# Reordering the per-slot expert pipeline of the MoE half on the tensor and vector queues, with a shorter gather look-ahead and a later final table look-up

A Trainium2 kernel in raw Bass, reviewed for correctness before it was run.

## The reference

~~~python
import numpy as np
import jax
import jax.numpy as jnp
def _softmax(x, axis=-1):
    return jax.nn.softmax(x, axis=axis)
def _gelu(x):
    return jax.nn.gelu(x, approximate=True)
def _silu(x):
    return jax.nn.silu(x)
def _sigmoid(x):
    return jax.nn.sigmoid(x)
def _layernorm(x, axis=-1, eps=1e-05):
    m = jnp.mean(x, axis=axis, keepdims=True)
    v = jnp.var(x, axis=axis, keepdims=True)
    return (x - m) / jnp.sqrt(v + eps)
def _scatter_add(tgt, idx, src, axis=0):
    return tgt.at[idx].add(src)
def _segment_sum(src, seg, n):
    return jax.ops.segment_sum(src, seg, n)
kernel_name = 'mk_macaron_d1_jaxref_r8_179046'
def setup_inputs(seed: int=0):
    np.random.seed(seed)
    _w = jnp.asarray
    def _L0_attn_setup():
        import jax, jax.numpy as jnp
        import numpy as np
        EPS_FEAT = 1.0 + 0.0001
        EPS_DEN = 1e-06
        def _linear_attention(x, W_qkv, b_qkv, W_out, b_out, num_heads=16):
            B, L, D = x.shape
            H = num_heads
            E = D // H
            qkv = x @ W_qkv + b_qkv
            q, k, v = jnp.split(qkv, 3, axis=-1)
            q = q.reshape(B, L, H, E)
            k = k.reshape(B, L, H, E)
            v = v.reshape(B, L, H, E)
            q = jax.nn.elu(q * E ** (-0.5)) + EPS_FEAT
            k = jax.nn.elu(k) + EPS_FEAT
            qL = jnp.moveaxis(q, 1, 0)
            kL = jnp.moveaxis(k, 1, 0)
            vL = jnp.moveaxis(v, 1, 0)
            kv0 = jnp.zeros((B, H, E, E), dtype=x.dtype)
            ks0 = jnp.zeros((B, H, E), dtype=x.dtype)
            def step(carry, qkv_t):
                kv_s, k_s = carry
                q_t, k_t, v_t = qkv_t
                kv_s = kv_s + jnp.einsum('bhe,bhf->bhef', k_t, v_t)
                k_s = k_s + k_t
                num = jnp.einsum('bhe,bhef->bhf', q_t, kv_s)
                den = jnp.einsum('bhe,bhe->bh', q_t, k_s)[..., None] + EPS_DEN
                return ((kv_s, k_s), num / den)
            _, out = jax.lax.scan(step, (kv0, ks0), (qL, kL, vL))
            out = jnp.moveaxis(out, 0, 1).reshape(B, L, D)
            return out @ W_out + b_out
        key = jax.random.key(seed)
        k1, k2, k3 = jax.random.split(key, 3)
        B, L, D = (4, 512, 128)
        x = jax.random.normal(k1, (B, L, D), dtype=jnp.float32)
        W_qkv = jax.random.normal(k2, (D, 3 * D), dtype=jnp.float32) / np.sqrt(D)
        b_qkv = jnp.zeros((3 * D,), dtype=jnp.float32)
        W_out = jax.random.normal(k3, (D, D), dtype=jnp.float32) / np.sqrt(D)
        b_out = jnp.zeros((D,), dtype=jnp.float32)
        return {'x': x, 'W_qkv': W_qkv, 'b_qkv': b_qkv, 'W_out': W_out, 'b_out': b_out}
    _L0_attn_in = _L0_attn_setup()
    def _L0_ffn_setup():
        import jax, jax.numpy as jnp
        import numpy as np
        E = 64
        K = 6
        CAP = 64
        ROUTE_SCALE = 1.0
        key = jax.random.key(seed)
        ks = jax.random.split(key, 9)
        B, S, D, I = (2, 128, 128, 88)
        SI = 2 * I
        s = 0.02
        return {'x': jax.random.normal(ks[0], (B, S, D), jnp.float32), 'gate_w': jax.random.normal(ks[1], (E, D), jnp.float32) * s, 'gate_b': jnp.zeros((E,), jnp.float32), 'w1': jax.random.normal(ks[2], (E, I, D), jnp.float32) * s, 'w2': jax.random.normal(ks[3], (E, D, I), jnp.float32) * s, 'w3': jax.random.normal(ks[4], (E, I, D), jnp.float32) * s, 'ws1': jax.random.normal(ks[5], (SI, D), jnp.float32) * s, 'ws2': jax.random.normal(ks[6], (D, SI), jnp.float32) * s, 'ws3': jax.random.normal(ks[7], (SI, D), jnp.float32) * s}
    _L0_ffn_in = _L0_ffn_setup()
    _d = {'L0_attn_x': _L0_attn_in['x'], 'L0_attn_W_qkv': _L0_attn_in['W_qkv'], 'L0_attn_b_qkv': _L0_attn_in['b_qkv'], 'L0_attn_W_out': _L0_attn_in['W_out'], 'L0_attn_b_out': _L0_attn_in['b_out'], 'L0_ffn_gate_w': _L0_ffn_in['gate_w'], 'L0_ffn_gate_b': _L0_ffn_in['gate_b'], 'L0_ffn_w1': _L0_ffn_in['w1'], 'L0_ffn_w2': _L0_ffn_in['w2'], 'L0_ffn_w3': _L0_ffn_in['w3'], 'L0_ffn_ws1': _L0_ffn_in['ws1'], 'L0_ffn_ws2': _L0_ffn_in['ws2'], 'L0_ffn_ws3': _L0_ffn_in['ws3']}
    _x0 = _d['L0_attn_x']
    _d['L0_attn_x'] = jax.random.normal(jax.random.fold_in(jax.random.key(seed), 1), (8, 512, 128), dtype=_x0.dtype)
    del _x0
    return _d
def reference(L0_attn_x, L0_attn_W_qkv, L0_attn_b_qkv, L0_attn_W_out, L0_attn_b_out, L0_ffn_gate_w, L0_ffn_gate_b, L0_ffn_w1, L0_ffn_w2, L0_ffn_w3, L0_ffn_ws1, L0_ffn_ws2, L0_ffn_ws3):
    def _L0_attn_ref(x, W_qkv, b_qkv, W_out, b_out):
        import jax, jax.numpy as jnp
        import numpy as np
        EPS_FEAT = 1.0 + 0.0001
        EPS_DEN = 1e-06
        def _linear_attention(x, W_qkv, b_qkv, W_out, b_out, num_heads=16):
            B, L, D = x.shape
            H = num_heads
            E = D // H
            qkv = x @ W_qkv + b_qkv
            q, k, v = jnp.split(qkv, 3, axis=-1)
            q = q.reshape(B, L, H, E)
            k = k.reshape(B, L, H, E)
            v = v.reshape(B, L, H, E)
            q = jax.nn.elu(q * E ** (-0.5)) + EPS_FEAT
            k = jax.nn.elu(k) + EPS_FEAT
            qL = jnp.moveaxis(q, 1, 0)
            kL = jnp.moveaxis(k, 1, 0)
            vL = jnp.moveaxis(v, 1, 0)
            kv0 = jnp.zeros((B, H, E, E), dtype=x.dtype)
            ks0 = jnp.zeros((B, H, E), dtype=x.dtype)
            def step(carry, qkv_t):
                kv_s, k_s = carry
                q_t, k_t, v_t = qkv_t
                kv_s = kv_s + jnp.einsum('bhe,bhf->bhef', k_t, v_t)
                k_s = k_s + k_t
                num = jnp.einsum('bhe,bhef->bhf', q_t, kv_s)
                den = jnp.einsum('bhe,bhe->bh', q_t, k_s)[..., None] + EPS_DEN
                return ((kv_s, k_s), num / den)
            _, out = jax.lax.scan(step, (kv0, ks0), (qL, kL, vL))
            out = jnp.moveaxis(out, 0, 1).reshape(B, L, D)
            return out @ W_out + b_out
        return _linear_attention(x, W_qkv, b_qkv, W_out, b_out)
    def _L0_ffn_ref(x, gate_w, gate_b, w1, w2, w3, ws1, ws2, ws3):
        import jax, jax.numpy as jnp
        import numpy as np
        E = 64
        K = 6
        CAP = 64
        ROUTE_SCALE = 1.0
        shape = x.shape
        D = shape[-1]
        xf = x.reshape(-1, D)
        T = xf.shape[0]
        scores = jax.nn.softmax(xf @ gate_w.T, axis=-1)
        _, idx = jax.lax.top_k(scores + gate_b, K)
        weights = jnp.take_along_axis(scores, idx, axis=1) * ROUTE_SCALE
        flat_e = idx.reshape(-1)
        order = jnp.argsort(flat_e)
        se = flat_e[order]
        counts = jnp.bincount(flat_e, length=E)
        starts = jnp.cumsum(counts) - counts
        pos = jnp.arange(T * K) - starts[se]
        tok = order // K
        xb = jnp.zeros((E, CAP, D), xf.dtype).at[se, pos].set(xf[tok], mode='drop')
        h = jax.nn.silu(jnp.einsum('ecd,eid->eci', xb, w1)) * jnp.einsum('ecd,eid->eci', xb, w3)
        yb = jnp.einsum('eci,edi->ecd', h, w2)
        valid = (pos < CAP).astype(xf.dtype)
        contrib = yb[se, jnp.minimum(pos, CAP - 1)]
        wf = weights.reshape(-1)[order] * valid
        y = jnp.zeros_like(xf).at[tok].add(contrib * wf[:, None])
        z = jax.nn.silu(xf @ ws1.T) * (xf @ ws3.T) @ ws2.T
        return (y + z).reshape(shape)
    x = L0_attn_x
    x = x + 0.5 * _L0_ffn_ref(_layernorm(x, axis=-1), L0_ffn_gate_w, L0_ffn_gate_b, L0_ffn_w1, L0_ffn_w2, L0_ffn_w3, L0_ffn_ws1, L0_ffn_ws2, L0_ffn_ws3)
    x = x + _L0_attn_ref(_layernorm(x, axis=-1), L0_attn_W_qkv, L0_attn_b_qkv, L0_attn_W_out, L0_attn_b_out)
    x = x + 0.5 * _L0_ffn_ref(_layernorm(x, axis=-1), L0_ffn_gate_w, L0_ffn_gate_b, L0_ffn_w1, L0_ffn_w2, L0_ffn_w3, L0_ffn_ws1, L0_ffn_ws2, L0_ffn_ws3)
    return x
_drawn_inputs = setup_inputs
def setup_inputs(seed=0):
    import zlib
    import numpy as np
    out = dict(_drawn_inputs(seed))
    spreads = {'L0_attn_b_qkv': (0.0, 0.1), 'L0_attn_b_out': (0.0, 0.1), 'L0_ffn_gate_b': (0.0, 0.8)}
    factors = {'L0_ffn_gate_w': 8.0,
     'L0_ffn_w1': 8.0,
     'L0_ffn_w2': 8.0,
     'L0_ffn_w3': 8.0,
     'L0_ffn_ws1': 8.0,
     'L0_ffn_ws2': 8.0,
     'L0_ffn_ws3': 8.0}
    for name, (base, spread) in spreads.items():
        noise = np.random.default_rng([zlib.crc32(name.encode()), seed]).standard_normal(out[name].shape)
        drawn = base * np.exp(spread * noise) if base else spread * noise
        out[name] = jnp.asarray(drawn.astype(out[name].dtype))
    for name, factor in factors.items():
        out[name] = (out[name] * factor).astype(out[name].dtype)
    return out
~~~

## The kernel before

This version passed the check below.

Parts that the change does not touch are left out, as marked.

~~~python
from contextlib import ExitStack
import concourse.bass as bass
from concourse import mybir
ALU = mybir.AluOpType
ACT = mybir.ActivationFunctionType
AX = mybir.AxisListType.X
F32 = mybir.dt.float32
BF16 = mybir.dt.bfloat16
I32 = mybir.dt.int32
P = 128
TOPK = 6
CAP = 64
LN_EPS = 1e-5
FEAT_EPS = 1e-4
DEN_EPS = 1e-6
HEADS = 16
CHUNK = 32
def macaron_kernel(nc, x, w_qkv, b_qkv, w_out, b_out, gate_wT, gate_b, w1T, w2T, w3T, ws1T, ws2T, ws3T, out):
    B, L, D = x.shape
    T = B * L
    NI = T // P
    NE = gate_wT.shape[1]
    I = w1T.shape[2]
    NS = NE * CAP // P
    E = D // HEADS
    VW = HEADS * (E + 1)
    HV = VW // 2
    GW = 4 * (E + 1)
    NQ = L // P
    NC = P // CHUNK
    RC = NI + 1
    RWD = D + NE
    RING = 15
    AHEAD = 11
    NQT = 4
    HE = NE // NQT
    QSL = NS // NQT
    NG = 4
    GI = NI // NG
    NSH = NI // 4
    EARLY = 2
    SPREAD, ROW_TURN, MATCH = (4, 10, 18), (5, 11, 19), (6, 11, 19)
    QS = float(E) ** -0.5
    STATES = (0, 1)
    AFTER = ((), (0, 1), (2,), (3,))
    ctx = ExitStack()
    with ctx:
        def sb(name, shape, dt=F32):
            return ctx.enter_context(nc.sbuf_tensor(name, shape, dt))
        def sem(name):
            return ctx.enter_context(nc.semaphore(name))
        rows_d = nc.dram_tensor("rows_d", (T, RWD), F32, kind="Internal").ap()
        planes_d = [nc.dram_tensor(f"planes{f}_d", (2 * T, D), F32, kind="Internal").ap() for f in range(2)]
        attn_d = nc.dram_tensor("attn_d", (T, D), F32, kind="Internal").ap()
        X = sb("X", [P, NI, D])
        A = sb("A", [P, NI, D])
        XT = sb("XT", [P, T])
        Bb = sb("Bb", [P, NE * (2 * NI + 1)])
        Cb = sb("Cb", [P, 2 * NI * (NE + 2)])
        Eb = sb("Eb", [P, NE * NI])
        w1s = sb("w1s", [P, NE, I])
        w3s = sb("w3s", [P, NE, I])
        w2s = sb("w2s", [I, NE, D])
        ring = sb("ring", [P, 6 * P])
        ident = sb("ident", [P, P])
        before = sb("before", [P, P])
        causal = sb("causal", [P, CHUNK])
        own = sb("own", [P, VW])
        chm = sb("chm", [P, NC])
        upto = sb("upto", [P, NC])
        hm = sb("hm", [P, 4])
        c_of_p = sb("c_of_p", [P, 1])
        c32 = sb("c32", [P, 1])
        seg = sb("seg", [P, HE * NI], BF16)
        step_b = sb("step_b", [P, P], BF16)
        next_b = sb("next_b", [P, P], BF16)
        before_b = sb("before_b", [P, P], BF16)
        lo_b = sb("lo_b", [P, NE], BF16)
        plane0 = sb("plane0", [P, NS])
        ones = sb("ones", [CAP, CAP])
        gate_s = sb("gate_s", [P, NE])
        gateb = sb("gateb", [P, NE])
        ws1s = sb("ws1s", [P, 2 * I])
        ws3s = sb("ws3s", [P, 2 * I])
        ws2s = sb("ws2s", [I, 2, D])
        wqkv = sb("wqkv", [P, 3 * D])
        wout = sb("wout", [P, D])
        bq = sb("bq", [P, 3])
        bv = sb("bv", [P, D])
        bo = sb("bo", [P, D])
        st = sb("st", [P, 8, NI])
        top8 = sb("top8", [P, NI, 8])
        sl = sb("sl", [P, 2, NS])
        tok_i = sb("tok_i", [P, NS], I32)
        put_i = sb("put_i", [P, NS], I32)
        eps = sb("eps", [P, 1])
        zeros = sb("zeros", [P, 4 * D])
        PL = sb("PL", [P, NI * D])
        slot_ce = sb("slot_ce", [P, CAP, NE], BF16)
        bn = sb("bn", [P, NI, 6])
        mv = sb("mv", [P, NI, 2])
        A_flat = A[:, :, :].rearrange("p i d -> p (i d)")
        SC = Bb[:, 0:NI * NE].rearrange("p (i e) -> p i e", i=NI)
        G = Bb[:, NI * NE:2 * NI * NE].bitcast(BF16).rearrange("p (h c e) -> p h c e", h=NQT, c=CAP)
        GAT = A_flat[:, 0:RING * RWD].rearrange("p (s w) -> p s w", s=RING)
        DR = A_flat[:, RING * RWD:RING * RWD + NE * RC // 2].bitcast(BF16).rearrange("p (e r) -> p e r", e=NE)
        Y = Bb[:, 0:NS * D].rearrange("p (s d) -> p s d", s=NS)
        BI = Cb[:, 0:NI * (NE + 2)].rearrange("p (i e) -> p i e", i=NI)
        RP = Cb[:, NI * (NE + 2):2 * NI * (NE + 2)].rearrange("p (i e) -> p i e", i=NI)
        EX = Eb[:, :].rearrange("p (i e) -> p i e", i=NI)
        M = Bb[:, NI * NE + 2 * CAP * HE // 2:2 * NI * NE].bitcast(BF16).rearrange("p (e i) -> p e i", e=NE)
        CUM = Eb[:, NE * NI // 2:NE * NI].bitcast(BF16).rearrange("p (e i) -> p e i", e=NE)
        LE = top8[:, :, :].rearrange("p a b -> p (a b)").rearrange("p (s i) -> p s i", i=NI)
        ROWS = Eb[0:CAP, :].rearrange("p (s c) -> p s c", s=NS)
        SAME = Eb[CAP:P, :].rearrange("p (s c) -> p s c", s=NS)
        XBT = [ring[:, k * P:(k + 1) * P] for k in range(2)]
        o = 2 * P
        SG = [ring[0:I, o + k * P:o + (k + 1) * P] for k in range(2)]
        o += 2 * P
        GT = [ring[0:I, o + k * P:o + (k + 1) * P] for k in range(2)]
        SHE = [PL[0:I, 1024 * n:1024 * n + 512] for n in range(2 * EARLY)]
        H3E = [PL[0:I, 1024 * n + 512:1024 * n + 1024] for n in range(2 * EARLY)]
        SH = [Cb[0:I, 512 * k:512 * k + 512] for k in range(2)]
        HSL = [[Cb[0:I, 1024 + 512 * (2 * j + k):1536 + 512 * (2 * j + k)] for k in range(2)] for j in range(2)]
# ... lines 125 to 127 left out
        PR = A_flat[:, 0:4 * L]
        Q4 = A_flat[:, 4 * L:8 * L].rearrange("p (j t) -> p j t", j=4)
        VX = Bb[:, 0:NQ * NC * VW].rearrange("p (q h c f) -> p q h c f", q=NQ, h=HEADS, c=NC)
        o = NQ * NC * VW
        HTB, KT, QT = (Bb[:, o + k * L:o + (k + 1) * L] for k in range(3))
        SW = Cb[:, 0:NQ * NC * GW].rearrange("p (q c v) -> p q c v", q=NQ, c=NC)
        VN = Cb[:, o:o + NQ * VW].rearrange("p (q h f) -> p q h f", q=NQ, h=HEADS)
        EQ, RQ, AT, OO = (Eb[:, k * L:(k + 1) * L] for k in range(4))
        spare = w3s[:, :, :].rearrange("p e i -> p (e i)")
        QI, EK, RK = (spare[:, k * L:(k + 1) * L] for k in range(3))
        KN = spare[:, 4 * L + NQ * VW:4 * L + NQ * VW + NC * L].rearrange("p (c q k) -> p c q k", c=NC, q=NQ)
        AN = ring[:, 0:L].rearrange("p (c k) -> p c k", c=NC)
        bank = [ctx.enter_context(nc.psum_tensor(f"bank{k}", [P, 512], F32)) for k in range(4)]
        upper = ctx.enter_context(nc.psum_tensor("upper", [P, 4, 512], F32))
# ... lines 142 to 150 left out
        group_ready = sem("group_ready")
        w_in = [sem(f"w_in{h}") for h in range(NQT)]
        w3_in = sem("w3_in")
        zero_set = sem("zero_set")
# ... lines 155 to 171 left out
        dr_ps = sem("dr_ps")
        dr_sb = sem("dr_sb")
        table_ready = sem("table_ready")
        look_ps = sem("look_ps")
# ... lines 176 to 195 left out
        PRIMED = 1
# ... lines 197 to 230 left out
        HP = T // 2
        PLANES = (A_flat[:, 0:HP], A_flat[:, HP:T], PL[:, 0:HP], PL[:, HP:T])
        N_SMALL = 12
        SHARED = (1, 6)
        LOOK = (1, 6)
        EARLY_BANKS = ((6, 7), (0, 1))
# ... lines 237 to 251 left out
        def _(sp):
# ... lines 253 to 272 left out
            for f in range(2):
# ... lines 274 to 281 left out
                if f == 0:
                    for h in range(1, NQT):
                        load_experts(h)
                for k in range(2):
# ... lines 286 to 316 left out
        def _(pool):
# ... lines 318 to 366 left out
            for f in range(2):
# ... lines 368 to 392 left out
                for s in range(NS):
                    ahead = min(NS, s + AHEAD)
                    for t in range(fetched, ahead):
                        pool.wait_ge(tokens_ready, NQT * f + t // QSL + 1)
                        n = f * (NS // 8) + t // 8
                        if n:
# ... lines 399 to 418 left out
        def _(act):
# ... lines 420 to 450 left out
            def ffn(f):
# ... lines 452 to 467 left out
                def copy_differences(h):
                    act.wait_ge(dr_ps, NQT * f + h + 1)
                    act.activation(DR[:, HE * h:HE * h + HE, 0:NI], bank[3 + h % 2][:, :].rearrange("p (e i) -> p e i", e=HE),
                                   ACT.Copy).then_inc(dr_sb, 1)
                for h in range(2):
                    copy_differences(h)
# ... lines 474 to 563 left out
        def _(pe):
# ... lines 565 to 572 left out
            def ffn(f):
# ... lines 574 to 588 left out
                def shared_hidden(g, k):
# ... lines 590 to 594 left out
                    else:
                        pe.wait_ge(sh_gated, n)
                        if k == 0:
                            pe.wait_ge(z_added, f * NSH + g)
                            pe.wait_ge(same_ready, NQT * f + (2, 3, 3, 4, 4, 4)[g])
                        banks = SHARED
                    for w, bk in zip((ws1s, ws3s), banks):
                        ins = pe.matmul(bank[bk][0:I, :], w[:, k * I:(k + 1) * I], XT[:, 512 * g:512 * g + 512],
                                        start=True, stop=True)
                    ins.then_inc(sh_ps, 1)
                def shared_out(g):
                    n = f * NSH + g
                    if g == 0:
                        pe.wait_ge(tokens_ready, NQT * (f + 1))
                    pe.wait_ge(sh_gated, hidden_order(f, g, 1) + 1)
                    if n:
                        pe.wait_ge(z_added, n)
                    for i in range(4):
                        for k in range(2):
                            ins = pe.matmul(bank[SHARED[0]][:, i * D:(i + 1) * D], hs(g)[k][:, i * P:(i + 1) * P],
                                            ws2s[:, k, :], start=(k == 0), stop=(k == 1))
                    ins.then_inc(z_ps, 1)
                def differences(h):
                    ex = slice(HE * h, HE * h + HE)
                    pe.wait_ge(scanned, NQT * f + h + 1)
                    pe.matmul(bank[7][:, HE * h:HE * h + HE], before_b[:, :], CUM[:, ex, NI - 1], start=True, stop=True).then_inc(lo_ps, 1)
                    if h >= 2:
                        pe.wait_ge(dr_sb, NQT * f + h - 1)
                    bk = bank[3 + h % 2][:, :].rearrange("p (e i) -> p e i", e=HE)
                    pe.matmul(bk, step_b[:, :], CUM[:, ex, :], start=True, stop=False)
                    pe.matmul(bk, next_b[:, :], CUM[:, ex, NI - 1:NI].broadcast_to([P, HE, NI]), start=False, stop=True).then_inc(dr_ps, 1)
                def look_up(h):
                    pe.wait_ge(table_ready, NQT * f + h + 1)
                    pe.wait_ge(dr_sb, NQT * f + h + 1)
                    if h >= 2:
                        pe.wait_ge(tokens_ready, NQT * f + h - 1)
                    if h == 3:
                        pe.wait_ge(same_ready, NQT * f + 1)
                    for j in range(HE):
                        k, q = j % 2, j // 2
                        ins = pe.matmul(bank[LOOK[h % 2]][CAP * k:CAP * k + CAP, q * RC:(q + 1) * RC],
                                        G[:, h, :, j], DR[:, HE * h + j, :], start=True, stop=True)
                    ins.then_inc(look_ps, 1)
                for g in range(NSH - EARLY, NSH):
                    for k in range(2):
                        shared_hidden(g, k)
                pe.wait_ge(sh_silu, 2 * (f * NSH + EARLY))
                pe.wait_ge(cast_done, 1)
                for h in range(2):
                    differences(h)
                    look_up(h)
                if f:
                    pe.wait_ge(w3_in, 16)
                def xb_turn(s):
                    pe.wait_ge(gathered[s % 8], 16 * (f * (NS // 8) + s // 8 + 1))
                    if s >= 2:
                        pe.wait_ge(xbT_sb, f * NS + s - 1)
                    pe.transpose(bank[(0, 5)[s % 2]][:, 0:P], GAT[:, s % RING, 0:D], ident[:, :]).then_inc(xbT_ps, 1)
                def hidden(s):
                    if f == 0 and s % QSL == 0:
                        pe.wait_ge(w_in[s // QSL], 48)
                    pe.wait_ge(xbT_sb, f * NS + s + 1)
                    if s >= 2:
                        pe.wait_ge(gated, f * NS + s - 1)
                    for w, off in ((w1s, 0), (w3s, P)):
                        for k in range(2):
                            cols = slice(off + CAP * k, off + CAP * k + CAP)
                            ins = pe.matmul(bank[2 + s % 2][0:I, cols], w[:, 2 * s + k, :],
                                            XBT[s % 2][:, CAP * k:CAP * k + CAP], start=True, stop=True)
                    ins.then_inc(h_ps, 1)
                def token_rows(h):
                    pe.wait_ge(rows_set, NQT * f + h + 1)
                    if NQT * f + h:
                        pe.wait_ge(same_ready, NQT * f + h)
                    ss = slice(QSL * h, QSL * h + QSL)
                    pe.matmul(bank[LOOK[1]][CAP:P, :], ones[:, :], ROWS[:, ss, :].rearrange("p s c -> p (s c)"),
                              start=True, stop=True).then_inc(rows_ps, 1)
                def merge(s):
                    if s % QSL == 0:
                        pe.wait_ge(same_ready, NQT * f + s // QSL + 1)
                    pe.wait_ge(weighed, f * NS + s + 1)
                    pe.matmul(bank[(4, 7)[s % 2]][0:CAP, D:2 * D], SAME[:, s, :], Y[CAP:P, s, :], start=True, stop=True)\
                        .then_inc(merged, 1)
                def expert_out(s):
                    pe.wait_ge(gated, f * NS + s + 1)
                    if s >= 2:
                        pe.wait_ge(y_sb, f * NS + s - 1)
                    for k in range(2):
                        ins = pe.matmul(bank[(4, 7)[s % 2]][CAP * k:CAP * k + CAP, 0:D], GT[s % 2][:, CAP * k:CAP * k + CAP],
                                        w2s[:, 2 * s + k, :], start=True, stop=True)
                    ins.then_inc(y_ps, 1)
                for s in range(NS + 3):
                    if s < NS:
                        xb_turn(s)
                    if s >= 3:
                        merge(s - 3)
                    if 1 <= s <= NS:
                        hidden(s - 1)
                    if s == 2:
                        pe.wait_ge(dr_sb, NQT * (f + 1))
                    if 2 <= s < NS + 2:
                        expert_out(s - 2)
                    if s in ROW_TURN:
                        token_rows(1 + ROW_TURN.index(s))
                    if s == 0:
                        differences(2)
                        look_up(2)
                        token_rows(0)
                    elif s == 1:
                        differences(3)
                    elif s == 2:
                        look_up(3)
                    part = shared_part(s)
                    if part and part[1] < 2:
                        shared_hidden(*part)
                    elif part:
                        shared_out(part[0])
            ffn(0)
            for g in range(NSH):
                xT(1, g)
            pe.wait_ge(xT_sb, 2 * NSH)
            for s in (v_ps, sc_ps, kv_ps, o_ps):
                pe.sem_inc(s, PRIMED)
            def project(b):
                pe.wait_ge(hTb_sb, b + 1)
                if not (isinstance(b, int) and b == 0):
                    pe.wait_ge(kv_sb, PRIMED + NQ * (b - 1))
                    pe.wait_ge(q_read, 2 * b)
                    pe.wait_ge(v_ready, b)
                    pe.wait_ge(k_read, 2 * b)
                pe.matmul(bank[0][:, :], wqkv[:, 0:D], HTB, start=True, stop=True).then_inc(qT_ps, 1)
                pe.matmul(bank[1][:, :], wqkv[:, D:2 * D], HTB, start=True, stop=True).then_inc(kT_ps, 1)
                for q in range(NQ):
                    ins = pe.matmul(bank[2][:, q * D:(q + 1) * D], HTB[:, q * P:(q + 1) * P], wqkv[:, 2 * D:3 * D],
                                    start=True, stop=True)
                ins.then_inc(v_ps, 1)
            def turn_k(b):
                if not (isinstance(b, int) and b == 0):
                    pe.wait_ge(oo_ready, PRIMED + b - 1)
                pe.wait_ge(k_ready, PRIMED + b + 1)
                for q in range(NQ):
                    ins = pe.transpose(bank[3][:, q * P:(q + 1) * P], KT[:, q * P:(q + 1) * P], ident[:, :])
                ins.then_inc(kn_ps, 1)
            def turn_out(b):
                if not (isinstance(b, int) and b == B - 1):
                    pe.wait_ge(kn_sb, PRIMED + NC * (b + 2))
                pe.wait_ge(an_ready, PRIMED + b + 1)
                for c in range(NC):
                    ins = pe.transpose(bank[3][:, c * P:(c + 1) * P], AN[:, c, :], ident[:, :])
                ins.then_inc(anT_ps, 1)
            def project_out(b):
                pe.wait_ge(anT_sb, PRIMED + b + 1)
                for c in range(NC):
                    ins = pe.matmul(bank[3][:, c * D:(c + 1) * D], AT[:, c * P:(c + 1) * P], wout[:, :],
                                    start=True, stop=True)
                ins.then_inc(pr_ps, 1)
            def step(b):
                project(b + 1)
                pe.wait_ge(q4_ready, 4 * b + 4)
                pe.wait_ge(k_ready, PRIMED + b + 1)
                turn_out(b - 1)
                for g in range(4):
                    rows = slice(32 * g, 32 * g + 32)
                    for q in range(NQ):
                        for c in range(NC):
                            t0 = q * P + c * CHUNK
                            ins = pe.matmul(bank[4 + g][CHUNK * c:CHUNK * c + CHUNK, q * P:(q + 1) * P]
                                            .rearrange("p (j t) -> p j t", j=4),
                                            KT[rows, t0:t0 + CHUNK], Q4[rows, :, t0:t0 + CHUNK],
                                            start=True, stop=True)
                    ins.then_inc(sc_ps, 1)
                    if g == 1:
                        pe.wait_ge(kn_sb, PRIMED + NC * (b + 1))
                        pe.wait_ge(v_ready, b + 1)
                        pe.wait_ge(q_read, 2 * (b + 2))
                        pe.wait_ge(k_read, 2 * (b + 2))
                    for q in AFTER[g]:
                        if q >= len(STATES):
                            pe.wait_ge(kv_sb, PRIMED + NQ * b + q + 1 - len(STATES))
                        for c in range(NC if q < NQ - 1 else NC - 1):
                            for j in range(4):
                                ins = pe.matmul(bank[STATES[q % len(STATES)]][32 * j:32 * j + 32, c * GW:(c + 1) * GW],
                                                KN[:, c, q, 32 * j:32 * j + 32],
                                                VN[:, q, 4 * j:4 * j + 4, :].rearrange("p h f -> p (h f)"),
                                                start=True, stop=True)
                        ins.then_inc(kv_ps, 1)
                project_out(b - 1)
                pe.wait_ge(vx_ready, PRIMED + NC * (b + 1))
                for h in range(HEADS):
                    if h % 4 == 0:
                        pe.wait_ge(sc_sb, 4 * b + h // 4 + 1)
                    if h == HEADS - 1:
                        pe.wait_ge(kv_sb, PRIMED + NQ * (b + 1))
                        pe.wait_ge(sb_ready, (NQ - 1) * (b + 1))
                        pe.wait_ge(qi_ready, b + 1)
                    ob = bank[4 + h // 4][:, 0:NC * GW].rearrange("p (c h f) -> p c h f", c=NC, h=4)
                    for q in range(NQ):
                        o = (h // 4) * L + q * P + (h % 4) * CHUNK
                        pe.matmul(ob[32 * q:32 * q + 32, :, h % 4, :], PR[:, o:o + CHUNK],
                                  VX[:, q, h, :, :], start=(h % 4 == 0), stop=False, skip_group_check=True)
                for g in range(4):
# ... lines 796 to 815 left out
        def _(dve):
# ... lines 817 to 869 left out
            def ffn(f):
# ... lines 871 to 901 left out
                    return dve.tensor_scalar(M[:, :, tiles], RP[:, tiles, 0:NE].rearrange("p i e -> p e i"), -2.5e30, None,
                                             ALU.is_le)
                dve.memset(BI[:, :, NE:NE + 1], -1e30)
                dve.memset(BI[:, :, NE + 1:NE + 2], -2e30)
                shift(0)
                shift(1)
                total(0)
                shift(2)
                total(1)
                top(0)
                shift(3)
                total(2)
                top(1)
                total(3)
                top(2)
                then(top(3))
                def scan(h):
                    ex = slice(HE * h, HE * h + HE)
                    dve.tensor_tensor_scan(CUM[:, ex, :].rearrange("p e i -> p (e i)"), seg[:, :],
                                           M[:, ex, :].rearrange("p e i -> p (e i)"), 0.0, ALU.mult, ALU.add)\
                        .then_inc(scanned, 1)
                def table(h):
                    ex = slice(HE * h, HE * h + HE)
                    dve.wait_ge(lo_ps, NQT * f + h + 1)
                    then(dve.tensor_scalar(lo_b[:, ex], bank[7][:, ex], float(CAP), None, ALU.min))
                    dve.tensor_tensor(G[:, h, :, :], slot_ce[:, :, ex], lo_b[:, ex].unsqueeze(1).broadcast_to([P, CAP, HE]),
                                      ALU.is_ge).then_inc(table_ready, 1)
                def slots(h):
                    ss = slice(QSL * h, QSL * h + QSL)
                    dve.wait_ge(look_ps, NQT * f + h + 1)
                    bk = bank[LOOK[h % 2]][:, 0:QSL * RC].rearrange("p (s r) -> p s r", s=QSL)
                    then(dve.tensor_scalar(LE[:, 0:QSL, :], bk[:, :, 0:NI], c_of_p[:, 0:1], None, ALU.is_le))
                    then(dve.tensor_reduce(sl[:, 0, ss], LE[:, 0:QSL, :], AX, ALU.add))
                    then(dve.tensor_tensor(sl[:, 1, ss], sl[:, 0, ss], bk[:, :, NI], ALU.add))
                    dve.tensor_copy(tok_i[:, ss], sl[:, 1, ss])
                    dve.scalar_tensor_tensor(put_i[0:CAP, ss], sl[0:CAP, 1, ss], 2.0, plane0[0:CAP, ss], ALU.mult, ALU.add)\
                        .then_inc(tokens_ready, 1)
                def spread(h):
                    ss = slice(QSL * h, QSL * h + QSL)
                    dve.tensor_tensor(ROWS[:, ss, :], ident[0:CAP, 0:CAP].unsqueeze(1).broadcast_to([CAP, QSL, CAP]),
                                      sl[0:CAP, 1, ss].unsqueeze(2).broadcast_to([CAP, QSL, CAP]), ALU.mult).then_inc(rows_set, 1)
                def match(h):
                    ss = slice(QSL * h, QSL * h + QSL)
                    dve.wait_ge(rows_ps, NQT * f + h + 1)
                    then(dve.tensor_tensor(SAME[:, ss, :], bank[LOOK[1]][CAP:P, :].rearrange("p (s c) -> p s c", s=QSL),
                                           sl[CAP:P, 1, ss].unsqueeze(2).broadcast_to([CAP, QSL, CAP]), ALU.is_equal))
                    then(dve.tensor_reduce(sl[CAP:P, 0, ss], SAME[:, ss, :], AX, ALU.max))
                    then(dve.scalar_tensor_tensor(sl[CAP:P, 0, ss], sl[CAP:P, 0, ss], float(T), sl[CAP:P, 1, ss], ALU.mult, ALU.add))
                    dve.scalar_tensor_tensor(put_i[CAP:P, ss], sl[CAP:P, 0, ss], 2.0, plane0[CAP:P, ss], ALU.mult, ALU.add)\
                        .then_inc(same_ready, 1)
                scan(0)
                scan(1)
                table(0)
                slots(0)
                scan(2)
                table(1)
                scan(3)
                slots(1)
                spread(0)
                table(2)
                def gate(s):
                    dve.wait_ge(silu_done, f * NS + s + 1)
                    if s >= 2:
                        dve.wait_ge(y_ps, f * NS + s - 1)
                    dve.tensor_tensor(GT[s % 2], SG[s % 2], bank[2 + s % 2][0:I, P:2 * P], ALU.mult).then_inc(gated, 1)
                def shared_gate(g, k):
                    n = hidden_order(f, g, k)
                    dve.wait_ge(sh_silu, n + 1)
                    if early(g):
                        h = n % (2 * NSH)
                        dve.tensor_tensor(SHE[h], SHE[h], H3E[h], ALU.mult).then_inc(sh_gated, 1)
                        return
                    if f or g >= 2:
                        dve.wait_ge(z_ps, f * NSH + g - 1)
                    dve.tensor_tensor(HSL[g % 2][k], SH[k], bank[SHARED[1]][0:I, :], ALU.mult).then_inc(sh_gated, 1)
                def shared_add(g):
                    xg = X[:, 4 * g:4 * g + 4, :].rearrange("p i d -> p (i d)")
                    dve.wait_ge(z_ps, f * NSH + g + 1)
                    dve.scalar_tensor_tensor(xg, bank[SHARED[0]][:, :], 0.5, xg, ALU.mult, ALU.add).then_inc(z_added, 1)
                def weigh(s):
                    dve.wait_ge(y_ps, f * NS + s + 1)
                    for k in range(2):
                        rows = slice(CAP * k, CAP * k + CAP)
                        col = D + 2 * s + k
                        ins = dve.tensor_scalar(Y[rows, s, :], bank[(4, 7)[s % 2]][rows, 0:D], GAT[rows, s % RING, col:col + 1], None,
                                                ALU.mult)
                    ins.then_inc(weighed, 1)
                def add_second(s):
                    dve.wait_ge(merged, f * NS + s + 1)
                    dve.tensor_tensor(Y[0:CAP, s, :], bank[(4, 7)[s % 2]][0:CAP, D:2 * D], Y[0:CAP, s, :], ALU.add).then_inc(y_sb, 1)
                for s in range(NS + 3):
                    if 1 <= s <= NS:
                        gate(s - 1)
                    if s == 1:
                        match(0)
                    if s >= 3:
                        add_second(s - 3)
                    if 2 <= s < NS + 2:
                        weigh(s - 2)
                    if s == 1:
                        slots(2)
                    elif s == 2:
                        table(3)
                    elif s == 3:
                        slots(3)
                    elif s in SPREAD:
                        spread(1 + SPREAD.index(s))
                    elif s in MATCH:
                        match(1 + MATCH.index(s))
                    if s in (3, 4):
                        for k in range(2):
                            shared_gate(NSH - EARLY + s - 3, k)
                    part = shared_part(s)
                    if part and part[1] < 2:
                        shared_gate(*part)
                    elif part:
                        shared_add(part[0])
            ffn(0)
            norm(1)
            then(dve.memset(VN, 1.0))
            for s in (q_ready, k_ready, kv_sb, oo_ready, an_ready):
                dve.sem_inc(s, PRIMED)
            def feature(b, k, e, r, dst, last_readers):
                dve.wait_ge((q_read, k_read)[k], 2 * (b + 1))
                dve.tensor_scalar(e, e, 1.0, FEAT_EPS, ALU.min, ALU.add).then_inc(phi_step, 1)
                dve.wait_ge(phi_step, 2 * b + k + 1)
                if not (isinstance(b, int) and b == 0 and k == 0):
                    dve.wait_ge(*last_readers)
                dve.tensor_tensor(dst, e, r, ALU.add).then_inc((q_ready, k_ready)[k], 1)
            def value(b):
                dve.wait_ge(v_ps, PRIMED + b + 1)
                if not (isinstance(b, int) and b == 0):
                    dve.wait_ge(vx_ready, PRIMED + NC * b)
                    dve.wait_ge(kv_ps, PRIMED + NQ * b)
                dve.tensor_tensor(VN[:, :, :, 0:E],
                                  bank[2][:, :].rearrange("p (q h f) -> p q h f", q=NQ, h=HEADS),
                                  bv[:, :].rearrange("p (h f) -> p h f", h=HEADS).unsqueeze(1)
                                  .broadcast_to([P, NQ, HEADS, E]), ALU.add).then_inc(v_ready, 1)
            def q_feature(b):
                n = 0 if isinstance(b, int) and b == 0 else b
                feature(b, 0, EQ, RQ, QT, (qi_ready, n))
            def k_feature(b):
                feature(b, 1, EK, RK, KT, (sc_ps, PRIMED + 4 * b))
            def project_bias(b):
                dve.wait_ge(pr_ps, PRIMED + b + 1)
                dve.wait_ge(oo_stored, PRIMED + b)
                dve.tensor_tensor(OO.rearrange("p (c d) -> p c d", c=NC),
                                  bank[3][:, :].rearrange("p (c d) -> p c d", c=NC),
                                  bo[:, :].unsqueeze(1).broadcast_to([P, NC, D]), ALU.add).then_inc(oo_ready, 1)
            def step(b, first=False, last=False):
                if not last:
                    q_feature(b + 1)
                for g in range(4):
                    dve.wait_ge(sc_ps, PRIMED + 4 * b + g + 1)
                    if g == 0:
                        dve.wait_ge(o_ps, PRIMED + b)
                    dve.tensor_tensor(PR[:, g * L:(g + 1) * L].rearrange("p (n t) -> p n t", t=CHUNK),
                                      bank[4 + g][:, :].rearrange("p (n t) -> p n t", t=CHUNK),
                                      causal[:, :].unsqueeze(1).broadcast_to([P, L // CHUNK, CHUNK]),
                                      ALU.mult).then_inc(sc_sb, 1)
                    for q in AFTER[g]:
                        n = NC if q < NQ - 1 else NC - 1
                        dve.wait_ge(kv_ps, PRIMED + NQ * b + q + 1)
                        dve.tensor_tensor(SW[:, q, 0:n, :].rearrange("p c (j f) -> p c j f", j=4),
                                          bank[STATES[q % len(STATES)]][:, 0:n * GW].rearrange("p (c j f) -> p c j f", c=n, j=4),
                                          hm[:, :].unsqueeze(1).unsqueeze(3).broadcast_to([P, n, 4, E + 1]),
                                          ALU.mult).then_inc(kv_sb, 1)
                        if q:
                            dve.wait_ge(kv_sb, PRIMED + NQ * b + q + 1)
                            if q > 1:
                                dve.wait_ge(sb_ready, (NQ - 1) * b + q - 1)
                            dve.tensor_tensor(SW[:, q, 0:n, :], SW[:, q, 0:n, :],
                                              SW[:, q - 1, NC - 1:NC, :].broadcast_to([P, n, GW]), ALU.add).then_inc(sb_ready, 1)
                if last:
                    dve.sem_inc(k_ready, 1)
                else:
                    k_feature(b + 1)
                if not first:
                    project_bias(b - 1)
                if not last:
                    value(b + 1)
                dve.wait_ge(o_ps, PRIMED + b + 1)
                dve.wait_ge(anT_ps, PRIMED + b)
                ob = upper[:, :, 0:NC * GW].rearrange("p g (n f) -> p g n f", f=E + 1)
                den = top8[:, 0:8, :].rearrange("p a b -> p (a b)")
                rec = top8[:, 8:16, :].rearrange("p a b -> p (a b)")
                dve.tensor_scalar(den.rearrange("p (g n) -> p g n", g=4), ob[:, :, :, E], DEN_EPS, None, ALU.add).then_inc(o_step, 1)
                dve.wait_ge(o_step, 2 * b + 1)
                dve.reciprocal(rec, den).then_inc(o_step, 1)
# ... lines 1091 to 1105 left out
def kernel(**inputs):
# ... lines 1107 to 1129 left out
    for name, v in laid.items():
        v = _np.ascontiguousarray(v)
        arrays[f"in_{name}"] = v
        args.append(nc.dram_tensor(f"in_{name}", v.shape, _mybir.dt.from_np(v.dtype), kind="ExternalInput").ap())
    out = nc.dram_tensor("out_x", laid["x"].shape, _mybir.dt.from_np(laid["x"].dtype), kind="ExternalOutput").ap()
# ... lines 1135 to 1138 left out
~~~

## The change

The change shortens the expert pipeline by one trip: each slot's duplicate-merge and its final add now run in the same trip as its weighting, so the loops take `NS + 2` trips instead of `NS + 3`. On the tensor queue `expert_out` goes ahead of `hidden`, and on the vector queue `weigh` goes ahead of `gate`, so that `merge` finds its weighted rows ready and the hidden matmuls cover the wait. The last quarter's `look_up` moves one trip later so as not to hold up the first slots. The gather look-ahead drops from 11 to 10 to match the shorter pipeline.

~~~diff
--- before.py
+++ after.py
@@ -30,9 +30,9 @@
     NC = P // CHUNK
     RC = NI + 1
     RWD = D + NE
     RING = 15
-    AHEAD = 11
+    AHEAD = 10
     NQT = 4
     HE = NE // NQT
     QSL = NS // NQT
     NG = 4
@@ -682,28 +682,28 @@
                     for k in range(2):
                         ins = pe.matmul(bank[(4, 7)[s % 2]][CAP * k:CAP * k + CAP, 0:D], GT[s % 2][:, CAP * k:CAP * k + CAP],
                                         w2s[:, 2 * s + k, :], start=True, stop=True)
                     ins.then_inc(y_ps, 1)
-                for s in range(NS + 3):
+                for s in range(NS + 2):
                     if s < NS:
                         xb_turn(s)
-                    if s >= 3:
-                        merge(s - 3)
+                    if s == 2:
+                        pe.wait_ge(dr_sb, NQT * (f + 1))
+                    if s >= 2:
+                        expert_out(s - 2)
                     if 1 <= s <= NS:
                         hidden(s - 1)
-                    if s == 2:
-                        pe.wait_ge(dr_sb, NQT * (f + 1))
-                    if 2 <= s < NS + 2:
-                        expert_out(s - 2)
+                    if s >= 2:
+                        merge(s - 2)
                     if s in ROW_TURN:
                         token_rows(1 + ROW_TURN.index(s))
                     if s == 0:
                         differences(2)
                         look_up(2)
                         token_rows(0)
                     elif s == 1:
                         differences(3)
-                    elif s == 2:
+                    elif s == 3:
                         look_up(3)
                     part = shared_part(s)
                     if part and part[1] < 2:
                         shared_hidden(*part)
@@ -988,17 +988,17 @@
                     ins.then_inc(weighed, 1)
                 def add_second(s):
                     dve.wait_ge(merged, f * NS + s + 1)
                     dve.tensor_tensor(Y[0:CAP, s, :], bank[(4, 7)[s % 2]][0:CAP, D:2 * D], Y[0:CAP, s, :], ALU.add).then_inc(y_sb, 1)
-                for s in range(NS + 3):
+                for s in range(NS + 2):
+                    if s >= 2:
+                        weigh(s - 2)
                     if 1 <= s <= NS:
                         gate(s - 1)
                     if s == 1:
                         match(0)
-                    if s >= 3:
-                        add_second(s - 3)
-                    if 2 <= s < NS + 2:
-                        weigh(s - 2)
+                    if s >= 2:
+                        add_second(s - 2)
                     if s == 1:
                         slots(2)
                     elif s == 2:
                         table(3)
~~~

## The check

The check is the build for the chip, then a run in the instruction-level simulator with its race detector on. The run must end, and the outputs must be finite and agree with the reference within bounds. The ways it can end:

A. it passes
B. a data race: two accesses to the same memory (SBUF, PSUM or DRAM) that nothing orders, a PSUM bank conflict among them
C. a semaphore race: a wait that different increments can meet, or an increment or clear that is not ordered with a wait and can change what the wait sees
D. deadlock or hang: instructions wait on each other for ever, whether the build finds the cycle, the simulator stops, or the run times out
E. NaN or inf turns up in an output or on the way
F. wrong values: finite, but they differ from the reference by more than the check allows
G. a read of memory that was never written or still holds another tile's data, or an access out of bounds
H. the build refuses the kernel: no space, an operand or instruction that the hardware rules do not allow, or a check of the builder such as low-precision accumulation
I. the chip stops the program with an error

## The review, before the run

Sizes: NS = 32, QSL = 8, HE = 16, NSH = 8. Trip s of the new loops runs:
- PE: `xb_turn(s)`, `expert_out(s-2)`, `hidden(s-1)`, `merge(s-2)`, then rows and look-ups.
- DVE: `weigh(s-2)`, `gate(s-1)`, `add_second(s-2)`, then slots and tables.

**Cycles between PE and DVE.** `expert_out(s-2)` needs `gate(s-2)` from DVE trip s-1 and `add_second(s-4)` from trip s-2. `weigh(s-2)` needs that `expert_out`. `gate(s-1)` needs `hidden(s-1)`, which precedes `merge`. `merge(s-2)` needs `weigh(s-2)`, and `add_second(s-2)` needs `merge(s-2)`. No cycle.

**`same_ready`.** `merge(0)`, `merge(8)`, `merge(16)` and `merge(24)` run at PE trips 2, 10, 18 and 26. The matches run at DVE trips 1, 6, 11 and 19. Safe.

**Steady-state banks 4 and 7.** `merge` waits `weighed`. `expert_out(s)` waits `y_sb` for slot s-2. `weigh` and `add_second` wait `y_ps` and `merged`. Safe from slot 2 on.

**GT, SG, banks 2 and 3.** The waits in `gate` and `hidden` are unchanged and still cover reuse.

**Ring.** With AHEAD = 10, pool trip s fetches at most slot s+9 into the place of slot s-6. Given that the pool's elided store waits for `y_sb`, that slot is finished. `tokens_ready` 3 is first needed at pool trip 7 and 4 at trip 15, well after `slots(2)` and `slots(3)`.

**Bank 6.** `look_up(3)` waits `same_ready` 1. `slots(3)` reads it at DVE trip 3. `token_rows(1)` at PE trip 5 waits for `spread(1)`, which follows `slots(3)`. Safe.

**Bank 4 at the start.** `pe.wait_ge(dr_sb, NQT * (f + 1))` still precedes `expert_out(0)`, so ACT has copied `differences(3)` out. Safe.

**Bank 7 at the start: least trusted.** `differences(3)` at PE trip 1 writes `bank[7][:, HE * h:HE * h + HE]`, columns 48:64. `table(3)` reads them at DVE trip 2: `dve.tensor_scalar(lo_b[:, ex], bank[7][:, ex], ...)`. `expert_out(1)` at PE trip 3 writes `bank[(4, 7)[s % 2]][..., 0:D]`, which is bank 7, columns 0:128, on both partition halves. The bytes overlap.

In the old order `look_up(3)` ran at PE trip 2 with `pe.wait_ge(table_ready, NQT * f + h + 1)`. That put `table(3)` before `expert_out(1)`. It now runs at trip 3, after `expert_out(1)`, `hidden(2)` and `merge(1)`.

Remaining waits before `expert_out(1)`:
- `gated` ≥ 2 is met by `gate(1)`, which precedes `add_second(0)` and `table(3)` in DVE trip 2.
- `merge(0)` waits `weighed` 1, met by the first DVE step of that trip.
- `xb_turn(3)` waits `gathered[3]` and `xbT_sb` 2. The gather needs only `tokens_ready` 1, and the copy follows earlier transposes.
- The `y_sb` wait is skipped, because slot 1 fails `if s >= 2`.
- A shared part cannot sit at trip 2: `shared_hidden(0, 0)` needs `same_ready` 2, from DVE trip 6.

After `table(3)`, the next DVE step is `weigh(1)`, which itself waits for `expert_out(1)`. The only signal from `table(3)` that PE consumes is `table_ready`, and PE reads it too late.

The overlap is likely in time as well. Once `merge(0)` finishes, DVE runs `add_second(0)` and then `table(3)`, while PE needs only one transpose before `expert_out(1)`. The Trainium skill's PSUM page says two engines on one bank and quadrant must be ordered by semaphore, since the hardware does not arbitrate. If the write wins, `lo_b` for experts 48 to 63 holds expert outputs and routing for that quarter is wrong. A race detector should object before any output comparison. Both `ffn(0)` and `ffn(1)` have the gap.

**Trip 34 removed.** `shared_part` is not shown; a part placed on that trip would be lost. This is a small doubt.

**Numerics and shapes.** No operand, dtype or formula changes.

Chances: A 4%, B 87%, C 1%, D 3%, E 1%, F 3%, G 1%, H 0%, I 0%.

Forecast: B

## The result

The version failed with a data race.

~~~text
PsumBankConflict: PSUM bank conflict (core 0): DVE READ(upper) and the earlier PE WRITE(upper) both use PSUM bank 7, partitions 0-31, and nothing orders them: the earlier instruction is PE instruction #149 and engine DVE is only synchronized with PE instructions through #147. Two engines may not access one 2048-byte PSUM bank within the same 32-partition quadrant at the same time, reads included and whether or not their bytes overlap (here partitions 0-63 on PE and 0-127 on DVE): the bank is one single-ported RAM per partition and the hardware does not arbitrate. On trn2 the NEFF runs to completion and NRT reports TRAINIUM_NC_ERROR_TYPE_PSUM_COLLISION (NRT_EXEC_COMPLETED_WITH_ERR, code 1004), a colliding read can return corrupted data and a colliding Activation or DVE write is mostly dropped; measured for every pairing of a PE write, an Activation read or write and a DVE read or write in one block, clean across quadrants and across banks. Order the two with a semaphore wait, or put them on different banks. (neuron-cc's scheduler fences such pairs, in a pass concourse does not run; Tile serializes the accesses to each PSUM bank.)
Prior Instruction I-2079 :  PE Matmult wait:S[gated]>=2 out=[dt.float32@upper_set+1536:[[2048, 64], [1, 128]]] in=[dt.float32@w2s_set+256:[[8192, 88], [1, 128]], dt.float32@ring_set+640:[[768, 88], [1, 64]]] start_tensor_calc=True stop_tensor_calc=True tile_size=(128, 64) tile_position=(0, 0) 
Current Instruction I-4187 : DVE TensorScalarPtr wait:S[lo_ps]>=4 out=[dt.bfloat16@lo_b_set+48:[[64, 128], [1, 16]]] in=[dt.float32@upper_set+1584:[[2048, 128], [1, 16]], 64] op0=AluOpType.min reverse0=False op1=AluOpType.bypass reverse1=False apply_transpose=False is_tensor_scalar_addr=False is_scalar_tensor_tensor=False is_tensor_tensor_scan=False negate_second_output=False  update:S[dve_step]++1
~~~

## The repair

A later version passed the same check. Against the failing version:

~~~diff
--- before.py
+++ after.py
@@ -682,18 +682,20 @@
                     for k in range(2):
                         ins = pe.matmul(bank[(4, 7)[s % 2]][CAP * k:CAP * k + CAP, 0:D], GT[s % 2][:, CAP * k:CAP * k + CAP],
                                         w2s[:, 2 * s + k, :], start=True, stop=True)
                     ins.then_inc(y_ps, 1)
                 for s in range(NS + 2):
                     if s < NS:
                         xb_turn(s)
                     if s == 2:
                         pe.wait_ge(dr_sb, NQT * (f + 1))
+                    if s == 3:
+                        pe.wait_ge(table_ready, NQT * (f + 1))
                     if s >= 2:
                         expert_out(s - 2)
                     if 1 <= s <= NS:
                         hidden(s - 1)
                     if s >= 2:
                         merge(s - 2)
                     if s in ROW_TURN:
                         token_rows(1 + ROW_TURN.index(s))
                     if s == 0:
@@ -994,19 +996,18 @@
                         weigh(s - 2)
                     if 1 <= s <= NS:
                         gate(s - 1)
                     if s == 1:
                         match(0)
                     if s >= 2:
                         add_second(s - 2)
                     if s == 1:
                         slots(2)
-                    elif s == 2:
                         table(3)
                     elif s == 3:
                         slots(3)
                     elif s in SPREAD:
                         spread(1 + SPREAD.index(s))
                     elif s in MATCH:
                         match(1 + MATCH.index(s))
                     if s in (3, 4):
                         for k in range(2):
~~~

## Which parts matter

Each of these was run through the same check:

- only the part of the repair at lines 691 to 691 (from `if s >= 2:`) of the failing version: passed the check
- only the part of the repair at lines 1003 to 1003 (from `elif s == 2:`) of the failing version: passed the check

## Why

**Cause.** Moving the last look-up from `elif s == 2:` to `elif s == 3:` on the tensor queue removed the only ordering that the printed code shows between two uses of bank 7. Those uses are `table(3)` on DVE and `expert_out(1)` on PE.

**What the message names.** The DVE instruction waits `S[lo_ps]>=4` and reads `upper_set+1584`. With f = 0, `NQT * f + h + 1` equals 4 for h = 3. Bank 7 is the last of the four banks of `upper`, at offset 3 × 512 = 1536, and 48 = `HE * h`. This is the `tensor_scalar` in `table(3)`.

The PE instruction waits `S[gated]>=2`, so s + 1 = 2 and s = 1. Its weights at `w2s_set+256` are expert 2 × 1 + 0. Its output starts at `upper_set+1536` with 128 columns on 64 partitions. This is the k = 0 matmul of `expert_out(1)`, and it covers columns 48 to 63, which `table(3)` reads.

**Order before the change.** On PE, `differences(3)` ran at trip 1 and `look_up(3)` at trip 2. `expert_out(1)` ran at trip 3. `look_up(3)` begins with `pe.wait_ge(table_ready, NQT * f + h + 1)`, so PE could not reach `expert_out(1)` until `table(3)` had finished. Nothing marked that wait as a guard of bank 7.

**Order after the change.** At PE trip 3, `expert_out(1)` precedes `look_up(3)`. On DVE, trip 2 runs `weigh(0)`, `gate(1)`, `add_second(0)`, then `table(3)`. The `gated` wait is met by `gate(1)`, ahead of `table(3)`. `expert_out(1)` skips the `y_sb` wait because of `if s >= 2:`.

On the DVE side, the last wait on PE before `table(3)` that advances the order is `merged` in `add_second(0)`. Between `merge(0)` and the k = 0 matmul of `expert_out(1)` the printed code has one PE matmul-type instruction, the transpose of `xb_turn(3)`. That fits "only synchronized with PE instructions through #147" against #149. The fit assumes that no shared part falls in trip 2 and that the waits take no number.

**The repair.** It has two parts, and each alone passed the check.
- `pe.wait_ge(table_ready, NQT * (f + 1))` at PE trip 3 stands directly before `expert_out(1)`. It waits for the increment at the end of `table(3)`, after bank 7 has been read. It states the dependence in the open.
- Removing `elif s == 2:` puts `table(3)` at DVE trip 1, after `slots(2)`. Now `gate(1)`, at trip 2, follows `table(3)` in the vector queue, so `gated` ≥ 2 implies that the bank has been read. The `then` around the `tensor_scalar` supports this: the message shows it incrementing `dve_step`, though the body of `then` is left out.

Both order the two accesses, so each cures the fault and neither merely hides it. Either is sufficient; the second is redundant as protection once the first is present. The repair leaves `AHEAD = 10`, the `NS + 2` trips and the new order of `weigh`, `gate`, `expert_out` and `merge` as they were, and those are not the fault.

**Not settled.** Returning `look_up(3)` to trip 2 should also restore the order (not run). By reading, `ffn(1)` has the same gap, but the run stopped in `ffn(0)`. No output of the failing version was compared.

## On a chip

Yes, it could do harm. The Trainium skill's PSUM page says that a PE write and a VectorE read of one bank and quadrant at the same time end with `PSUM_COLLISION` (status 1004) and that the read mostly returns wrong data. By the code, a write that merely lands first also puts expert outputs into part of `lo_b` for experts 48 to 63; neither outcome was run on a chip.

## The review in hindsight

The review was right in the letter and in the place. The deciding step was asking what the moved call had been ordering besides its own work: "In the old order `look_up(3)` ran at PE trip 2 with `pe.wait_ge(table_ready, NQT * f + h + 1)`. That put `table(3)` before `expert_out(1)`."

It then went through the main waits left on PE before `expert_out(1)` and argued that none of them depends on `table(3)`; it did not list the `dr_sb` wait of trip 2 there, which by the printed code depends on PE and ACT and not on `table(3)`. The report names the same two instructions, with the overlapping columns 48 to 63 and the `gated` ≥ 2 wait. No real flaw shows in that chain. The claim that `ffn(1)` has the same gap follows from the code but was not run.

## What to carry to other kernels

When an instruction with a semaphore wait is moved later in an engine's queue, list everything that used to stand behind that wait, because it may have guarded a buffer that the moved instruction never touches. For each write to a reused PSUM bank, find the last reader on each other engine and the semaphore that proves it done; a wait met by an instruction ahead of that reader proves nothing about it. Give the first trips of a pipeline their own check, since reuse waits such as the one under `if s >= 2:` are skipped there while set-up work may still hold the bank.
